# A change to a kernel

A Trainium2 kernel in raw Bass. Each change is traced through the code before it is run; then its result is given, and at the end why.

## The inputs

From the reference program:

~~~python
kernel_name = 'mk_xattn_ffn_d2_seqx_r4_27d458'
~~~

The reference program's inputs, by name, type and shape:

~~~text
x: float32 [8, 256, 256]
ctx_768: float32 [8, 256, 192]
L0_xattn_Wq: float32 [256, 512]
L0_xattn_Wk: float32 [192, 512]
L0_xattn_Wv: float32 [192, 512]
L0_xattn_Wo: float32 [512, 256]
L0_xattn_bo: float32 [256]
L0_ffn_ln1_w: float32 [256]
L0_ffn_ln1_b: float32 [256]
L0_ffn_w_qkv: float32 [256, 768]
L0_ffn_w_proj: float32 [256, 256]
L0_ffn_ln2_w: float32 [256]
L0_ffn_ln2_b: float32 [256]
L0_ffn_gate_w: float32 [256, 8]
L0_ffn_gate_b: float32 [8]
L0_ffn_w1: float32 [8, 256, 1024]
L0_ffn_w2: float32 [8, 1024, 256]
L1_xattn_Wq: float32 [256, 256]
L1_xattn_bq: float32 [256]
L1_xattn_Wk: float32 [192, 256]
L1_xattn_bk: float32 [256]
L1_xattn_Wv: float32 [192, 256]
L1_xattn_bv: float32 [256]
L1_ffn_router_W: float32 [256, 15]
L1_ffn_router_b: float32 [15]
L1_ffn_sW1: float32 [256, 256]
L1_ffn_sb1: float32 [256]
L1_ffn_sW2: float32 [256, 256]
L1_ffn_sb2: float32 [256]
L1_ffn_eW1: float32 [15, 256, 256]
L1_ffn_eb1: float32 [15, 256]
L1_ffn_eW2: float32 [15, 256, 256]
L1_ffn_eb2: float32 [15, 256]
~~~

## The kernel

This version passes the check below. Parts that the changes do not touch are left out, as marked.

~~~python
from contextlib import ExitStack
import concourse.bass as bass
from concourse import mybir
F32 = mybir.dt.float32
BF16 = mybir.dt.bfloat16
F16 = mybir.dt.float16
I32 = mybir.dt.int32
ALU = mybir.AluOpType
ACT = mybir.ActivationFunctionType
AX = mybir.AxisListType.X
P = 128
B, S, D = 8, 256, 256
NT = B * S // P
QT = S // P
KD = D // P
CP, KC = 96, 2
# ... lines 17 to 21 left out
E1, HID1, TOP1 = 15, 256, 3
# ... lines 23 to 29 left out
        self.eng, self.sem, self.base, self.k = eng, sem, base, 0
# ... lines 31 to 35 left out
def ge(eng, sem, value):
    if not isinstance(value, int) or value > 0:
        eng.wait_ge(sem, value)
class Carve:
    def __init__(self, region, words):
        self.region, self.words, self.at = region, words, 0
    def take(self, parts, *shape, dt=F32):
        n = 1
        for s in shape:
            n *= s
        w = n if dt in (F32, I32) else (n + 1) // 2
        v = self.region[0:parts, self.at:self.at + w]
        self.at += (w + 7) // 8 * 8
        assert self.at <= self.words, (self.at, self.words)
        if dt != F32:
            v = v.bitcast(dt)
        names = "abcd"[:len(shape)]
        if len(shape) > 1:
            v = v.rearrange("p (" + " ".join(names) + ") -> p " + " ".join(names), **dict(zip(names, shape)))
        return v
def tile2(t, b):
    return t[:, bass.ds(b * (QT * D), QT * D)]
def tile1(t, b, q):
    return t[:, bass.ds(b * (QT * D) + q * D, D)]
def layernorm(dve, ch, src, dst, ln, nth, done=None):
# ... lines 61 to 68 left out
    dve.tensor_scalar(var, mv[:, :, 1], EPS, None, ALU.add).then_inc(ln["var_ready"], 1)
    dve.wait_ge(ln["rstd_ready"], nth + 1)
    for q in range(QT):
        ins = dve.tensor_scalar(dst(q), src(q), mv[:, q, 0:1], rstd[:, q:q + 1], ALU.subtract, ALU.mult)
# ... lines 73 to 77 left out
def ln_stats(dve, ln, src, nth):
    for q in range(QT):
        dve.bn_stats(ln["stats"][:, q, :], src(q)).then_inc(ln["own"], 1)
def ln_variance(dve, ln, nth):
    dve.wait_ge(ln["own"], nth * 4 + 2)
    dve.memset(ln["spare"], 0.0)
    for q in range(QT):
        dve.bn_aggr(ln["mv"][:, q, :], ln["stats"][:, q, :]).then_inc(ln["own"], 1)
    dve.wait_ge(ln["own"], nth * 4 + 4)
    dve.tensor_scalar(ln["var"], ln["mv"][:, :, 1], EPS, None, ALU.add).then_inc(ln["var_ready"], 1)
# ... lines 88 to 90 left out
        ins = dve.tensor_scalar(dst(q), src(q), ln["mv"][:, q, 0:1], ln["rstd"][:, q:q + 1], ALU.subtract, ALU.mult)
    return ins
def ln_buffers(m, cv, tag):
    return dict(stats=cv.take(P, QT, 6), mv=cv.take(P, QT, 2), var=cv.take(P, QT), rstd=cv.take(P, QT),
                var_ready=m["sem"](tag + "var_ready"), rstd_ready=m["sem"](tag + "rstd_ready"), power=m["power"][:, :], spare=cv.take(P, 1), own=m["sem"](tag + "ln_own"))
# ... lines 96 to 98 left out
def build(nc, a, out):
    ctx = ExitStack()
    with ctx:
        def sb(name, shape, dt=F32):
            return ctx.enter_context(nc.sbuf_tensor(name, shape, dt))
        def sem(name):
            return ctx.enter_context(nc.semaphore(name))
# ... lines 106 to 110 left out
        W1WORDS = E0 * KD * HID0
        m["w1"] = sb("w1_all", [P, W1WORDS])
        m["w2"] = sb("w2_all", [P, W1WORDS])
        RW = 11000
        m["r"] = sb("r_all", [P, RW])
        m["RW"], m["W1WORDS"] = RW, W1WORDS
        m["ident"] = sb("ident", [P, P])
# ... lines 118 to 122 left out
        m["slots"] = sb("slots", [P, TOP1, NT], I32)
        m["owner"] = sb("owner", [P, 64], I32)
        m["top_p"] = sb("top_p", [P, TOP1, NT])
        m["cw"] = sb("cw", [P, NT, E1 + 1])
        m["psum"] = [ctx.enter_context(nc.psum_tensor(f"bank{i}", [P, 512], F32)) for i in range(8)]
        m["q_parts"] = nc.dram_tensor("q_parts", [2, 3, DH1, H1 // 2, 2 * S], BF16, kind="Internal").ap()
        m["k_parts"] = nc.dram_tensor("k_parts", [2, 6, DH1, H1 // 2, 2 * S], BF16, kind="Internal").ap()
        m["zs0"] = scratch("zs0", [TILES0 * P, D])
# ... lines 131 to 144 stand in the diff
        join1(nc, a, m, out)
def cross0(nc, a, m):
    cv, cr = Carve(m["w2"], m["W1WORDS"]), self0_weights(m)["carve"]
    n, W, FT = H0, DH0 + 1, H0 * DH0 // P
    wq, wo, bo = cv.take(P, KD, n * DH0), cv.take(P, FT, D), cv.take(P, D)
    wk, wv, ctxT = cv.take(CP, KC, n * DH0), cv.take(CP, KC, n * DH0), cv.take(CP, 2, KC, S)
# ... lines 151 to 153 left out
    pT = cr.take(P, 2, QT * S)
    p1 = pT.rearrange("p s n -> p (s n)").bitcast(BF16).rearrange("p (s k n two) -> p s k n two", s=2, k=QT, two=2)
    p2 = cr.take(P, 2, QT * S, dt=F16)
    v1, v2 = cr.take(P, 2, QT * n, W, dt=BF16), cr.take(P, 2, QT * n, W, dt=F16)
    nmax, rec, spare = cr.take(P, 2, QT), cr.take(P, 2, QT * 2), cr.take(P, 1)
# ... lines 159 to 167 stand in the diff
    NF, NTL = 7, 3
    def transposes(pe, bank, src):
        for k in range(2):
            for q in range(QT):
                ins = pe.transpose(bank[:, k * S + q * P:k * S + (q + 1) * P], src(k, q), ident[:, :])
# ... lines 173 to 209 left out
    def pe_side(pe, s, b, par, front, tail):
        f, t = b + 1, b - 1
        cx = ctxT[:, 1 - par]
        if front and s == 0:
            ge(pe, ctx_in[1 - par], 16 * ((f - (1 - par)) // 2) + 16 if isinstance(f, int) else 8 * (f - (1 - par)) + 16)
            ge(pe, f_act, NF * f)
            project(pe, f_ps[0], wk, KC, 0, cx).then_inc(f_job, 1)
        if front and s == 1:
            project(pe, f_ps[1], wk, KC, 2, cx).then_inc(f_job, 1)
# ... lines 219 to 229 left out
        if front and s in (6, 7):
            ge(pe, f_act, NF * f + 5)
            ge(pe, f_dve, 2 * f + 2)
            project(pe, f_ps[7 - s], wq, KD, 2 * (s - 6), xnT).then_inc(f_job, 1)
        if tail and s in (0, 2):
            ge(pe, att_done, (n // 2) * t + 2 + s)
            ge(pe, t_dve, NTL * t + s // 2)
            transposes(pe, t_ps, lambda k, q: att[:, q, (s + k) * P:(s + k + 1) * P]).then_inc(t_job, 1)
        if tail and s in (4, 5):
# ... lines 239 to 244 left out
            if s == 5:
                ins.then_inc(t_job, 1)
# ... lines 247 to 259 left out
    def act_E(act, b, h):
        ge(act, max_done, n * b + h + 1)
        ge(act, pt_full, n * b + h - 1)
        for q in range(QT):
            ins = act.activation(p[:, h % 2, q, :], s_ps[h % 2][:, q * S:(q + 1) * S], ACT.Exp,
                                 bias=nmax[:, h % 2, q:q + 1])
# ... lines 266 to 319 left out
    def dve_side(dve, s, b, par, front, tail):
# ... lines 321 to 324 left out
        if front and s == 1:
            ge(dve, f_job, NF * f - 2)
            ln_apply(dve, ln, lambda q: tile1(x, f, q), lambda q: xn[:, q, :], f).then_inc(xn_ready, 1)
        if front and s in (3, 4):
            i = s - 3
            ge(dve, f_act, NF * f + s)
            dve.tensor_tensor(v2[:, 1 - par, i * n:(i + 1) * n, 0:DH0], f_ps[i][:, :].rearrange("p (h w) -> p h w", h=n),
                              v1[:, 1 - par, i * n:(i + 1) * n, 0:DH0], ALU.subtract).then_inc(f_dve, 1)
        if tail and s in (1, 3):
            ge(dve, t_job, NTL * t + 1 + s // 2)
            dve.tensor_scalar(flat(attT[:, s - 1:s + 1, :]), t_ps[:, :], 1.0, None, ALU.mult).then_inc(t_dve, 1)
        if tail and s == 6:
            ge(dve, t_job, NTL * t + 3)
            ge(dve, bo_added, t + 1)
            dve.tensor_tensor(tile2(x, t), t_ps[:, :], tile2(x, t), ALU.add).then_inc(t_dve, 1)
# ... lines 340 to 352 left out
    def pool_turn(pool, b, par, front, heads, tail):
        if front:
            ln_power(pool, ln, b + 1)
            ge(pool, xn_ready, b + 2)
            pool.tensor_tensor(tile2(x, b + 1).rearrange("p (q d) -> p q d", q=QT),
                               tile2(x, b + 1).rearrange("p (q d) -> p q d", q=QT),
                               bo.unsqueeze(1).to_broadcast([P, QT, D]), ALU.add).then_inc(bo_added, 1)
    def turns(eng, turn):
# ... lines 361 to 364 left out
        with eng.Fori(1, B // 2 - 1) as i:
            turn(eng, i * 2 + 1, 1, True, True, True)
            turn(eng, i * 2 + 2, 0, True, True, True)
        turn(eng, B - 1, 1, False, True, True)
        turn(eng, B, 0, False, False, True)
# ... lines 370 to 383 stand in the diff
            wself = self0_weights(m)
            for name in ("wq", "wk", "wv", "wp", "ln1", "ln2", "ln2w", "ln2b", "gw", "gb"):
                src = a["s_" + name]
                if name in ("ln2w", "ln2b", "gb"):
                    src = src.partition_broadcast(P)
                sp.dma_start(wself[name], src).then_inc(m["w_self_in"], 16)
            w1v = m["w1"][:, :].rearrange("p (e n) -> p e n", e=E0)
            for b in range(B):
                if b + 2 < B:
                    sp.wait_ge(f_job, NF * b + 4)
                    sp.dma_start(ctxT[:, b % 2], a["ctxT"][b + 2]).then_inc(ctx_in[b % 2], 16)
                sp.dma_start(w1v[:, b, :], a["w1"][b]).then_inc(m["w1_in"], 16)
        @block.gpsimd
        def _(pool):
            pool.memset(v1.rearrange("p a g w -> p (a g) w")[:, :, DH0:W], 1.0).then_inc(start, 1)
            pool.memset(v2.rearrange("p a g w -> p (a g) w")[:, :, DH0:W], 0.0).then_inc(start, 1)
            pool.memset(m["power"][:, :], -0.5).then_inc(start, 1)
            pool.memset(m["cw"][:, :, :], 1.0).then_inc(start, 1)
            pool.memset(m["z"][:, :], 0.0).then_inc(start, 1)
            pool.wait_ge(start, 5)
            for name, tiles in (("zs0", TILES0), ("zs1", TILES1)):
                for t in range(0, tiles, NT):
                    k = min(NT, tiles - t)
# ... lines 407 to 420 stand in the diff
        def _(act):
            turns(act, act_turn)
        @block.vector
        def _(dve):
            dve.wait_ge(x_in, 16)
            turns(dve, dve_turn)
def self0_weights(m):
    cv = Carve(m["r"], m["RW"])
# ... lines 429 to 433 left out
def self0(nc, a, m):
    w = self0_weights(m)
    cv, cw = w["carve"], Carve(m["w2"], m["W1WORDS"])
    cw.at = m["W1WORDS"] // 2
# ... lines 438 to 440 left out
    pT = cv.take(P, 4, QT * S)
# ... lines 442 to 453 left out
    sem = m["sem"]
    ln = [ln_buffers(m, cv, f"s0_ln{i}_") for i in range(3)]
    (s_full, max_done, exp_done, pt_full, pt_ev, p2_dve, p2_pool, o_done, att_done, rec_ready, ones_set,
     f_job, f_act, f_dve, f_pool, t_job, t_act, t_dve, y0_ready, xn_ready, n2_ready, x_added, t_pool) = (
        sem("s0_" + s) for s in (
# ... lines 459 to 461 left out
    q_out, k_out = sem("s0_q_out"), sem("s0_k_out")
    half_in = [sem(f"s0_half_in{i}") for i in range(2)]
    qD, kD = m["q_parts"], m["k_parts"]
    s_ps, pt_ps, o_ps, f_ps, t_ps = m["psum"][0:2], m["psum"][2:4], m["psum"][4:6], m["psum"][6], m["psum"][7]
    x, z, ident = m["x"], m["z"], m["ident"]
# ... lines 467 to 578 left out
    def act_E(act, b, h):
        ge(act, max_done, n * b + h + 1)
        ge(act, pt_full, n * b + h - 1)
        for q in range(QT):
            ins = act.activation(p[:, h % 2, q, :], s_ps[h % 2][:, q * S:(q + 1) * S], ACT.Exp,
                                 bias=nmax[:, h % 2, q:q + 1])
# ... lines 585 to 589 left out
    def act_side(act, s, b, par, front, tail):
        f, t = b + 1, b - 1
        if front and s == 5:
            ge(act, f_job, 4 * f + 1)
            for k in range(KD):
                ins = act.activation(zT[:, k, :], f_ps[:, k * S:(k + 1) * S], ACT.Identity,
                                     bias=w["ln1"][:, 1, k:k + 1], scale=w["ln1"][:, 0, k:k + 1])
# ... lines 597 to 612 left out
        if tail and s == 13:
            ge(act, t_job, 4 * t + 3)
            for k in range(KD):
                ins = act.activation(z2T[:, k, :], t_ps[:, k * S:(k + 1) * S], ACT.Identity,
                                     bias=w["ln2"][:, 1, k:k + 1], scale=w["ln2"][:, 0, k:k + 1])
# ... lines 618 to 769 left out
    with nc.Block() as block:
        @block.sync
        def _(sp):
            w2v = m["w2"][:, :].rearrange("p (e n) -> p e n", e=E0)
            for e in range(E0 // 2):
                sp.dma_start(w2v[:, e, :], a["w2"][e]).then_inc(m["w2_in"], 16)
            sp_front(sp, 0, 0)
            sp_front(sp, 1, 1)
            with sp.Fori(0, B // 2 - 1) as i:
                sp_front(sp, i * 2 + 2, 0)
                sp_front(sp, i * 2 + 3, 1)
        @block.gpsimd
        def _(pool):
            pool.memset(v1.rearrange("p a g w -> p (a g) w")[:, :, DH1:W], 1.0).then_inc(ones_set, 1)
            pool.memset(v2.rearrange("p a g w -> p (a g) w")[:, :, DH1:W], 0.0).then_inc(ones_set, 1)
            pool.wait_ge(m["w_self_in"], 16 * NW)
            pool.wait_ge(m["zero_fill"], 16 * 6)
            pool.nop().then_inc(ones_set, 1)
            turns(pool, pool_turn)
        @block.tensor
        def _(pe):
            pe.wait_ge(ones_set, 3)
            pe.wait_ge(m["w_self_in"], 16 * NW)
            turns(pe, pe_turn)
        @block.scalar
        def _(act):
            act.wait_ge(m["w_self_in"], 16 * NW)
            turns(act, act_turn)
        @block.vector
        def _(dve):
            dve.wait_ge(ones_set, 3)
            dve.wait_ge(m["w_self_in"], 16 * NW)
            turns(dve, dve_turn)
def route(nc, a, m, which):
    E, top, tiles = (E0, 1, TILES0) if which == 0 else (E1, TOP1, TILES1)
    tag = f"r{which}_"
    cv = Carve(m["r"], m["RW"])
    if which == 0:
        cv.at = 4000
# ... lines 809 to 814 left out
    sem = m["sem"]
    own, oh_ready, rank_ready = sem(tag + "own"), sem(tag + "oh_ready"), sem(tag + "rank_ready")
    mask_in, slots_ready, sent = sem(tag + "mask_in"), sem(tag + "slots_ready"), sem(tag + "sent")
    lg = m["logits"][:, 0:NT * E].rearrange("p (t e) -> p t e", t=NT)
    ohb = m["oh_bf"][:, 0:NT * E]
# ... lines 820 to 825 stand in the diff
        return v.unsqueeze(1).to_broadcast([P, NT, E])
    with nc.Block() as block:
        @block.sync
        def _(sp):
            for dst, name in ((mask, "incl"), (rank, "rank"), (steps, "steps"), (jx, "jx")):
# ... lines 831 to 842 stand in the diff
            for t in range(NT - 1):
                pe.matmul(v[:, t + 1:NT, :], m["ones"][:, :],
# ... lines 845 to 857 stand in the diff
                dve.nop().then_inc(m["r1_shifted"], 1)
                dve.wait_ge(m["r1_exp"], 1)
                step(dve.tensor_reduce(mx, val, AX, ALU.add))
                step(dve.reciprocal(slotf, mx))
                step(dve.tensor_tensor(val, val, over_e(slotf), ALU.mult))
# ... lines 863 to 867 left out
                    step(dve.tensor_copy(m["top_p"][:, k, :], mx))
# ... lines 869 to 875 left out
            if which == 1:
# ... lines 877 to 879 left out
                step(dve.scalar_tensor_tensor(val, oh[2], -4.0, val, ALU.mult, ALU.add))
                step(dve.scalar_tensor_tensor(val, any_oh, 4.0, val, ALU.mult, ALU.add))
                step(dve.tensor_tensor(m["cw"][:, :, 0:E], oh[0],
                                       over_e(m["top_p"][:, 0, :]), ALU.mult))
                for k in (1, 2):
# ... lines 885 to 890 stand in the diff
                                   steps.unsqueeze(1).to_broadcast([P, E, NC]), ALU.is_gt))
            step(dve.tensor_reduce(padded, cmp, AX, ALU.add))
            step(dve.tensor_tensor(lt, mask, padded.unsqueeze(1).to_broadcast([P, E, E]), ALU.mult))
            step(dve.tensor_reduce(end, lt, AX, ALU.add))
# ... lines 895 to 897 left out
            for k in range(top):
                step(dve.tensor_tensor(val, eq, oh[k], ALU.mult))
                step(dve.tensor_reduce(slotf, val, AX, ALU.add))
                step(dve.tensor_copy(m["slots"][:, k, :], slotf))
                dve.nop().then_inc(slots_ready, 1)
            step(dve.tensor_tensor(own_cmp, jx.unsqueeze(2).to_broadcast([P, tiles, E]),
                                   end.unsqueeze(1).to_broadcast([P, tiles, E]), ALU.is_ge))
# ... lines 905 to 915 stand in the diff
            for k in range(top):
                pool.wait_ge(slots_ready, k + 1)
                for t in range(NT):
                    pool.indirect_dma_start(zs, bass.IndirectOffsetOnAxis(m["slots"][:, k, t:t + 1], 0),
                                            src[:, t * D:(t + 1) * D], None).then_inc(sent, 16)
            pool.wait_ge(sent, 16 * NT * top)
def moe(nc, a, m, which):
    E, HID, tiles = (E0, HID0, TILES0) if which == 0 else (E1, HID1, TILES1)
    MK = HID // P
# ... lines 925 to 927 left out
    cv = Carve(m["r"], m["RW"])
# ... lines 929 to 933 left out
    if which == 0:
        w1, w2 = m["w1"][:, 0:E * KD * HID], m["w2"][:, 0:E * MK * D]
    else:
        w1, w2 = m["w1"][:, 0:E * KD * HID], m["w1"][:, E * KD * HID:E * KD * HID + E * MK * D]
        b1T = cv.take(P, E, MK)
# ... lines 939 to 946 stand in the diff
    def T(pe, j, u, behind):
        p = u % 2
        pe.wait_ge(z_in[u], 16 * ((j - u) // U) + 16 if isinstance(j, int) else j * (16 // U) + (16 - 16 // U * u))
        if behind:
            pe.wait_ge(zT_ready, j)
        for k in range(KD):
            ins = pe.transpose(t_ps[:, k * P:(k + 1) * P], zt[:, u, k * P:(k + 1) * P], m["ident"][:, :])
        ins.then_inc(t_full, 1)
# ... lines 955 to 957 left out
    def H(pe, j, u, behind, e):
        p = u % 2
        pe.wait_ge(zT_ready, j + 1)
        if behind:
            pe.wait_ge(hid_ready, j)
# ... lines 963 to 966 left out
        ins.then_inc(h_full, 1)
    def G(pe, j, u, behind):
        p = u % 2
        pe.wait_ge(hid_ready, j + 1)
        if behind:
            pe.wait_ge(hT_ready, j)
        for i in range(MK):
            ins = pe.transpose(g_ps[i // 4][:, i % 4 * P:(i % 4 + 1) * P], hid[:, p, i * P:(i + 1) * P], m["ident"][:, :])
        ins.then_inc(g_full, 1)
    def Y(pe, j, u, behind, e):
        p = u % 2
        pe.wait_ge(hT_ready, j + 1)
        if behind:
            pe.wait_ge(y_ready, j - 1)
# ... lines 981 to 983 left out
        ins.then_inc(y_full, 1)
    def act_T(act, j, u):
        p = u % 2
        act.wait_ge(t_full, j + 1)
        act.copy(zT[:, p, :, :].rearrange("p k s -> p (k s)"), t_ps[:, 0:KD * P]).then_inc(zT_ready, 1)
    def act_H(act, j, u):
        p = u % 2
        act.wait_ge(h_full, j + 1)
# ... lines 992 to 994 left out
        ins.then_inc(hid_ready, 1)
    def dve_G(dve, j, u, e):
        p = u % 2
        dve.wait_ge(g_full, j + 1)
# ... lines 999 to 1006 left out
        ins.then_inc(hT_ready, 1)
    def dve_Y(dve, j, u, behind):
        dve.wait_ge(y_full, j + 1)
        if behind:
            dve.wait_ge(y_out[u], (j - u) * (16 // U))
        dve.tensor_copy(y[:, u, :], y_ps[u % 2][:, 0:D]).then_inc(y_ready, 1)
    def load(sp, j, u):
        sp.dma_start(zt[:, u, :], zs[bass.ds(j * P, P), :]).then_inc(z_in[u], 16)
    def store(sp, j, u):
        sp.wait_ge(y_ready, j + 1)
        sp.dma_start(ys[bass.ds(j * P, P), :], y[:, u, :]).then_inc(y_out[u], 16)
    TURNS = (tiles - 3) // U
    AHEAD = U + 1
    def sp_step(sp, j, u, more):
        if more:
            sp.wait_ge(t_full, j + AHEAD - U + 1)
# ... lines 1023 to 1039 left out
            dve_G(dve, j + 1, (u + 1) % U, e)
        dve_Y(dve, j, u, behind)
    with nc.Block() as block:
# ... lines 1043 to 1049 stand in the diff
            load(sp, U, 0)
            for j in range(U):
                sp_step(sp, j, j, True)
            with sp.Fori(1, TURNS - 1) as i:
                for u in range(U):
                    sp_step(sp, i * U + u, u, True)
            for j in range(U * (TURNS - 1), tiles):
                sp_step(sp, j, j % U, j + AHEAD < tiles)
            for u in range(U):
                sp.wait_ge(y_out[u], 16 * ((tiles + U - 1 - u) // U))
        @block.tensor
        def _(pe):
            if which == 0:
# ... lines 1063 to 1069 stand in the diff
            H(pe, 0, 0, False, e[0])
            T(pe, 2, 2, True)
            H(pe, 1, 1, True, e[1])
            G(pe, 0, 0, False)
            for j in range(U):
                pe_step(pe, j, j, j >= 2, e[j + 2], e[j])
            with pe.Fori(1, TURNS) as i:
                e = owners(mybir.EngineType.PE, i * U, U + 2)
                for u in range(U):
                    pe_step(pe, i * U + u, u, True, e[u + 2], e[u])
            e = list(owners(mybir.EngineType.PE, U * TURNS, tiles - U * TURNS)) + 2 * [None]
            for j in range(U * TURNS, tiles):
                pe_step(pe, j, j % U, True, e[j + 2 - U * TURNS], e[j - U * TURNS], tiles - j)
        @block.scalar
        def _(act):
            act_T(act, 0, 0)
            act_T(act, 1, 1)
            act_H(act, 0, 0)
            act_T(act, 2, 2)
            act_H(act, 1, 1)
            with act.Fori(0, TURNS) as i:
                for u in range(U):
                    act_step(act, i * U + u, u)
            for j in range(U * TURNS, tiles):
                act_step(act, j, j % U, tiles - j)
# ... lines 1095 to 1101 stand in the diff
                dve_step(dve, j, j, False, e[j + 1])
            with dve.Fori(1, TURNS) as i:
                e = owners(mybir.EngineType.DVE, i * U, U + 1)
                for u in range(U):
                    dve_step(dve, i * U + u, u, True, e[u + 1])
# ... lines 1107 to 1135 stand in the diff
    (kvq_job, att_job, ffn_job, kvq_act, att_act, ffn_act, kvq_dve, att_max, rec_ready, x3_ready, ffn_dve, xn_ready,
     n3_ready, z_kept, ones_set, w_in) = (sem("c1_" + s) for s in (
# ... lines 1138 to 1143 stand in the diff
    lg = m["logits"][:, 0:NT * E1]
    def transposes(pe, bank, src):
# ... lines 1146 to 1149 left out
    def product(pe, bank, width, lhsT, rhs, n):
        for i in range(2):
            for k in range(n):
                ins = pe.matmul(bank[:, i * width:(i + 1) * width], lhsT(i, k), rhs(i, k), start=(k == 0), stop=(k == n - 1))
        return ins
    def tile(t, i):
        return t[:, i * P:(i + 1) * P]
    def pe_turn(pe, b, par, first, second, third):
        f, t = b + 1, b - 1
        cx = ctxT[:, 1 - par]
        if second:
            ge(pe, kvq_act, 3 * b + 3)
            ge(pe, att_act, 2 * b - 1)
            product(pe, s_ps, S, lambda q, k: tile(qT[:, k], q), lambda q, k: kT[:, k, :], KD).then_inc(att_job, 1)
        if first:
            ge(pe, ctx_in[1 - par], 16 * ((f - (1 - par)) // 2) + 16 if isinstance(f, int) else 8 * (f - (1 - par)) + 16)
            ge(pe, kvq_act, 3 * f)
            product(pe, kq_ps, S, lambda i, k: tile(wk[:, k], i), lambda i, k: cx[:, k, :], KC).then_inc(kvq_job, 1)
        if third:
            ge(pe, n3_ready, t + 1)
            ge(pe, ffn_act, 2 * t)
            transposes(pe, xh_ps, n3).then_inc(ffn_job, 1)
        if second:
            ge(pe, att_act, 2 * b + 1)
            transposes(pe, pt_ps, p).then_inc(att_job, 1)
# ... lines 1175 to 1185 stand in the diff
            ge(pe, kvq_dve, b + 1)
            ge(pe, x3_ready, b)
            for q in range(QT):
                for kt in range(QT):
# ... lines 1190 to 1206 stand in the diff
            ge(act, att_max, b + 1)
            ge(act, att_job, 3 * b - 1)
            for q in range(QT):
                ins = act.activation(p[:, q, :], s_ps[:, q * S:(q + 1) * S], ACT.Exp, bias=nmax[:, q:q + 1])
            ins.then_inc(att_act, 1)
        if first:
            ge(act, kvq_job, 4 * f + 1)
            for i in range(KD):
# ... lines 1215 to 1230 stand in the diff
            ge(act, kvq_job, 4 * f + 4)
            for i in range(KD):
                ins = act.activation(qT[:, i, :], kq_ps[:, i * S:(i + 1) * S], ACT.Identity, bias=bqs[:, i:i + 1],
                                     scale=D ** -0.5)
            ins.then_inc(kvq_act, 1)
    def dve_turn(dve, b, par, first, second, third):
        f, t = b + 1, b - 1
        if second:
            ge(dve, att_job, 3 * b + 1)
# ... lines 1240 to 1251 stand in the diff
        if second:
            ge(dve, att_job, 3 * b + 3)
# ... lines 1254 to 1265 left out
        if first:
            ge(dve, kvq_job, 4 * f + 3)
            dve.tensor_tensor(v[:, :, 0:D], vl_ps[:, :].rearrange("p (q d) -> p q d", q=QT),
# ... lines 1269 to 1279 stand in the diff
        if second:
            ln_power(pool, ln[1], b)
            ge(pool, n3_ready, b + 1)
            pool.tensor_tensor(pool_spare, m["power"][:, 0:1], m["power"][:, 0:1], ALU.mult)
            pool.tensor_copy(tile2(z, b), n3.rearrange("p q d -> p (q d)")).then_inc(z_kept, 1)
# ... lines 1285 to 1294 left out
    with nc.Block() as block:
        @block.sync
        def _(sp):
            for dst, name in ((wk, "wk1"), (wv, "wv1"), (wq, "wq1"), (bqk, "bqk1"), (sw1, "sw1"), (sw2, "sw2"), (rw, "rw"),
                              (sb1, "sb1")):
                sp.dma_start(dst, a[name]).then_inc(w_in, 16)
            sp.dma_start(bv, a["bv1"].partition_broadcast(P)).then_inc(w_in, 16)
            sp.dma_start(rb, a["rb"].partition_broadcast(P)).then_inc(w_in, 16)
            for f in range(2):
                sp.dma_start(ctxT[:, f], a["ctxT"][f]).then_inc(ctx_in[f], 16)
            n = E1 * KD * HID1
            sp.dma_start(m["w1"][:, 0:n], a["ew1"]).then_inc(m["we_in"], 16)
            sp.dma_start(m["w1"][:, n:2 * n], a["ew2"]).then_inc(m["we_in"], 16)
            with sp.Fori(0, B // 2 - 1) as i:
                for par in range(2):
                    sp.wait_ge(kvq_job, i * 8 + (4 * par + 3))
                    sp.dma_start(ctxT[:, par], a["ctxT"][bass.ds(i * 2 + (par + 2), 1)].rearrange("o p k s -> (o p) k s"))\
                      .then_inc(ctx_in[par], 16)
# ... lines 1313 to 1318 stand in the diff
            pe.wait_ge(w_in, 160)
            pe.wait_ge(ones_set, 2)
            turns(pe, pe_turn)
        @block.scalar
        def _(act):
            act.wait_ge(w_in, 160)
            act.mul(bqs, bqk[:, 0, :], D ** -0.5).then_inc(ones_set, 1)
            turns(act, act_turn)
        @block.vector
        def _(dve):
# ... lines 1329 to 1390 stand in the diff
    from concourse import mybir as mb
    from concourse.bass_utils import run_bass_kernel_spmd as run
# ... lines 1393 to 1426 left out
    for i, (e, tiles) in enumerate(((E0, TILES0), (E1, TILES1))):
# ... lines 1428 to 1437 left out
    got = np.asarray(r.results[0]["out"])
    return np.ascontiguousarray(got.reshape(P, NT, D).transpose(1, 0, 2)).reshape(B, S, D)
~~~

## The check

Each version is built for the chip and then run in the instruction-level simulator with its race detector on. The run must end, and the outputs must be finite and agree with the reference within bounds. A version can fail by a data race, a semaphore race, a deadlock, NaN or inf, wrong values, a read of memory that it has not written, or a refusal by the build. The simulator fills memory that was never written with NaN and refuses most reads of bytes that still belong to an earlier tile.

## Change 1, to the kernel above

~~~diff
--- before.py
+++ after.py
@@ -131,14 +131,13 @@
         m["ys0"] = scratch("ys0", [TILES0 * P, D])
         m["zs1"] = scratch("zs1", [TILES1 * P, D])
         m["ys1"] = scratch("ys1", [TILES1 * P, D])
-        for s in ("const_in", "w1_in", "w2_in", "w_self_in", "zero_fill", "w_cross1_in", "we_in"):
+        for s in ("const_in", "w1_in", "w2_in", "w_self_in", "zero_fill", "we_in"):
             m[s] = sem(s)
         m["sem"] = sem
         cross0(nc, a, m)
         self0(nc, a, m)
         route(nc, a, m, 0)
         moe(nc, a, m, 0)
-        join0(nc, a, m)
         cross1(nc, a, m)
         route(nc, a, m, 1)
         moe(nc, a, m, 1)
@@ -159,9 +158,9 @@
     ln = ln_buffers(m, cr, "c0_")
     sem = m["sem"]
     (s_full, max_done, exp_done, pt_full, pt_ev, p2_done, o_done, att_done, rec_ready, f_job, f_act, f_dve, t_job,
-     t_dve, xn_ready, bo_added, start, x_in, wq_in, wkv_in, wo_in) = (sem("c0_" + s) for s in (
+     t_dve, xn_ready, bo_added, start, x_in, w_in) = (sem("c0_" + s) for s in (
          "s_full", "max_done", "exp_done", "pt_full", "pt_ev", "p2_done", "o_done", "att_done", "rec_ready", "f_job",
-         "f_act", "f_dve", "t_job", "t_dve", "xn_ready", "bo_added", "start", "x_in", "wq_in", "wkv_in", "wo_in"))
+         "f_act", "f_dve", "t_job", "t_dve", "xn_ready", "bo_added", "start", "x_in", "w_in"))
     ctx_in = [sem(f"c0_ctx_in{i}") for i in range(2)]
     ps, x, ident = m["psum"], m["x"], m["ident"]
     s_ps, pt_ps, o_ps, f_ps, t_ps = ps[0:2], ps[2], ps[3:5], ps[5:7], ps[7]
@@ -370,14 +369,14 @@
     with nc.Block() as block:
         @block.sync
         def _(sp):
-            sp.dma_start(wk, a["wk0"]).then_inc(wkv_in, 16)
+            sp.dma_start(wk, a["wk0"]).then_inc(w_in, 16)
             sp.dma_start(ctxT[:, 0], a["ctxT"][0]).then_inc(ctx_in[0], 16)
-            sp.dma_start(wv, a["wv0"]).then_inc(wkv_in, 16)
+            sp.dma_start(wv, a["wv0"]).then_inc(w_in, 16)
             sp.dma_start(x[:, :], a["x"]).then_inc(x_in, 16)
             sp.dma_start(m["ident"][:, :], a["ident"]).then_inc(m["const_in"], 16)
-            sp.dma_start(wq, a["wq0"]).then_inc(wq_in, 16)
-            sp.dma_start(wo, a["wo0"]).then_inc(wo_in, 16)
-            sp.dma_start(bo, a["bo0"].partition_broadcast(P)).then_inc(wo_in, 16)
+            sp.dma_start(wq, a["wq0"]).then_inc(w_in, 16)
+            sp.dma_start(wo, a["wo0"]).then_inc(w_in, 16)
+            sp.dma_start(bo, a["bo0"].partition_broadcast(P)).then_inc(w_in, 16)
             sp.dma_start(ctxT[:, 1], a["ctxT"][1]).then_inc(ctx_in[1], 16)
             sp.dma_start(m["upper"][:, :], a["upper"]).then_inc(m["const_in"], 16)
             sp.dma_start(m["ones"][:, :], a["ones"]).then_inc(m["const_in"], 16)
@@ -407,14 +406,12 @@
                     pool.dma_start(m[name][t * P:(t + k) * P, :].rearrange("(t p) d -> p t d", p=P),
                                    m["z"][:, 0:k * D].rearrange("p (t d) -> p t d", d=D))\
                         .then_inc(m["zero_fill"], 16)
-            pool.wait_ge(wo_in, 32)
+            pool.wait_ge(w_in, 16 * 5)
             turns(pool, pool_turn)
         @block.tensor
         def _(pe):
-            pe.wait_ge(wkv_in, 32)
+            pe.wait_ge(w_in, 16 * 5)
             pe.wait_ge(m["const_in"], 48)
-            pe.wait_ge(wq_in, 16)
-            pe.wait_ge(wo_in, 32)
             pe.wait_ge(start, 5)
             turns(pe, pe_turn)
         @block.scalar
@@ -820,6 +817,13 @@
     ranks, counts = m["psum"][0][:, 0:NT * E], m["psum"][1][:, 0:NT * E]
     zs = m[f"zs{which}"]
     src = m["z"]
+    if which == 1:
+        w = ffn1_buffers(m)
+        sw1, sw2, sb1, x3T, cs = w["sw1"], w["sw2"], w["sb1"], w["x3T"], w["carve"]
+        shT, b2, cwT = cs.take(P, B, KD, S), cs.take(E1 + 1, D), cs.take(E1 + 1, NT, P)
+        h_full, h_ready, cw_full, cwT_ready, y_full, y_added = (sem("s1_" + t) for t in (
+            "h_full", "h_ready", "cw_full", "cwT_ready", "y_full", "y_added"))
+        ps, x = m["psum"], m["x"]
     def over_e(v):
         return v.unsqueeze(2).to_broadcast([P, NT, E])
     def over_t(v):
@@ -831,12 +835,23 @@
                 n = dst.free_size()
                 flat = dst if len(dst.shape) == 2 else dst.rearrange("p a b -> p (a b)")
                 sp.dma_start(flat, a[name + str(which)].partition_broadcast(P)).then_inc(mask_in, 16)
+            if which == 1:
+                sp.dma_start(b2, a["b2"]).then_inc(mask_in, 16)
             if which == 0:
                 w2v = m["w2"][:, :].rearrange("p (e n) -> p e n", e=E0)
                 for e in range(E0 // 2, E0):
                     sp.dma_start(w2v[:, e, :], a["w2"][e]).then_inc(m["w2_in"], 16)
         @block.tensor
         def _(pe):
+            if which == 1:
+                for b in range(B):
+                    if b >= 2:
+                        pe.wait_ge(h_ready, b - 1)
+                    for i in range(KD):
+                        for k in range(KD):
+                            ins = pe.matmul(ps[2 + b % 2][:, i * S:(i + 1) * S], sw1[:, k, i * P:(i + 1) * P],
+                                            x3T[:, k, b * S:(b + 1) * S], start=(k == 0), stop=(k == KD - 1))
+                    ins.then_inc(h_full, 1)
             pe.wait_ge(oh_ready, 1)
             pe.matmul(ranks, m["upper"][:, :], ohb, start=True, stop=False)
             v = ranks.rearrange("p (t e) -> p t e", t=NT)
@@ -845,13 +860,31 @@
                           ohb[:, t * E:(t + 1) * E].unsqueeze(1).to_broadcast([P, NT - 1 - t, E]),
                           start=False, stop=(t == NT - 2))
             pe.matmul(counts, m["ones"][:, :], ohb, start=True, stop=True).then_inc(rank_ready, 1)
+            if which == 1:
+                pe.wait_ge(oh_ready, 2)
+                for j in range(4):
+                    for t in range(4):
+                        ins = pe.transpose(ps[4 + j][0:E1 + 1, t * P:(t + 1) * P], m["cw"][:, 4 * j + t, :], m["ident"][:, :])
+                    ins.then_inc(cw_full, 1)
+                pe.wait_ge(mask_in, 80)
+                pe.wait_ge(h_ready, B)
+                for b in range(B):
+                    pe.wait_ge(cwT_ready, b // 2 + 1)
+                    if b >= 2:
+                        pe.wait_ge(y_added, b - 1)
+                    for q in range(QT):
+                        y = ps[2 + b % 2][:, q * D:(q + 1) * D]
+                        for k in range(KD):
+                            pe.matmul(y, shT[:, b, k, q * P:(q + 1) * P], sw2[:, k, :], start=(k == 0), stop=False)
+                        ins = pe.matmul(y, cwT[:, QT * b + q, :], b2, start=False, stop=True)
+                    ins.then_inc(y_full, 1)
         @block.vector
         def _(dve):
             ch = Chain(dve, own, 0)
             def step(ins):
                 ch.done(ins)
                 ch.wait()
-            dve.wait_ge(mask_in, 64)
+            dve.wait_ge(mask_in, 64 if which == 0 else 80)
             if which == 1:
                 step(dve.tensor_reduce(mx, lg, AX, ALU.max))
                 step(dve.tensor_tensor(val, lg, over_e(mx), ALU.subtract))
@@ -885,6 +918,8 @@
                     step(dve.tensor_tensor(eq, oh[k], over_e(m["top_p"][:, k, :]), ALU.mult))
                     step(dve.tensor_tensor(m["cw"][:, :, 0:E], m["cw"][:, :, 0:E], eq, ALU.add))
             dve.tensor_copy(ohb, total.rearrange("p t e -> p (t e)")).then_inc(oh_ready, 1)
+            if which == 1:
+                dve.nop().then_inc(oh_ready, 1)
             dve.wait_ge(rank_ready, 1)
             step(dve.tensor_reduce(cnt, counts.rearrange("p (t e) -> p e t", t=NT), AX, ALU.add))
             step(dve.tensor_tensor(cmp, cnt.unsqueeze(2).to_broadcast([P, E, NC]),
@@ -905,11 +940,25 @@
             step(dve.tensor_reduce(own_f, own_cmp, AX, ALU.add))
             step(dve.tensor_scalar(own_f, own_f, float(E - 1), None, ALU.min))
             step(dve.tensor_copy(m["owner"][:, 0:tiles], own_f))
+            if which == 1:
+                for b in range(B):
+                    dve.wait_ge(y_full, b + 1)
+                    dve.tensor_tensor(tile2(x, b), tile2(x, b), ps[2 + b % 2][:, :], ALU.add).then_inc(y_added, 1)
         if which == 1:
             @block.scalar
             def _(act):
                 act.wait_ge(m["r1_shifted"], 1)
                 act.activation(val, val, ACT.Exp).then_inc(m["r1_exp"], 1)
+                for b in range(B):
+                    act.wait_ge(h_full, b + 1)
+                    for i in range(KD):
+                        ins = act.activation(shT[:, b, i, :], ps[2 + b % 2][:, i * S:(i + 1) * S], ACT.Relu,
+                                             bias=sb1[:, i:i + 1])
+                    ins.then_inc(h_ready, 1)
+                for j in range(4):
+                    act.wait_ge(cw_full, j + 1)
+                    act.copy(cwT[:, 4 * j:4 * j + 4, :].rearrange("p t s -> p (t s)"), ps[4 + j][0:E1 + 1, :])\
+                       .then_inc(cwT_ready, 1)
         @block.gpsimd
         def _(pool):
             pool.wait_ge(m["zero_fill"], 16 * 6)
@@ -939,8 +988,8 @@
     sem = m["sem"]
     z_in = [sem(tag + f"z_in{i}") for i in range(U)]
     y_out = [sem(tag + f"y_out{i}") for i in range(U)]
-    t_full, zT_ready, h_full, hid_ready, g_full, hT_ready, y_full, y_ready, b_in = (
-        sem(tag + s) for s in ("t_full", "zT_ready", "h_full", "hid_ready", "g_full", "hT_ready", "y_full", "y_ready", "b_in"))
+    t_full, zT_ready, h_full, hid_ready, g_full, hT_ready, y_full, y_ready = (
+        sem(tag + s) for s in ("t_full", "zT_ready", "h_full", "hid_ready", "g_full", "hT_ready", "y_full", "y_ready"))
     ps = m["psum"]
     t_ps, h_ps, g_ps, y_ps = ps[0], ps[1:3], ps[3:5], ps[5:7]
     zs, ys = m[f"zs{which}"], m[f"ys{which}"]
@@ -1043,7 +1092,7 @@
         @block.sync
         def _(sp):
             if which == 1:
-                sp.dma_start(b1T.rearrange("p e k -> p (e k)"), a["eb1T"]).then_inc(b_in, 16)
+                sp.dma_start(b1T.rearrange("p e k -> p (e k)"), a["eb1T"]).then_inc(m["we_in"], 16)
             for j in range(U):
                 load(sp, j, j)
             sp.wait_ge(t_full, 1)
@@ -1063,7 +1112,7 @@
                 pe.wait_ge(m["w1_in"], 16 * E0)
                 pe.wait_ge(m["w2_in"], 16 * E0)
             else:
-                pe.wait_ge(m["we_in"], 32)
+                pe.wait_ge(m["we_in"], 48)
             e = owners(mybir.EngineType.PE, 0, U + 2)
             T(pe, 0, 0, False)
             T(pe, 1, 1, True)
@@ -1095,7 +1144,7 @@
         @block.vector
         def _(dve):
             if which == 1:
-                dve.wait_ge(b_in, 16)
+                dve.wait_ge(m["we_in"], 48)
             e = owners(mybir.EngineType.DVE, 0, U + 1)
             dve_G(dve, 0, 0, e[0])
             for j in range(U):
@@ -1107,29 +1156,21 @@
             e = list(owners(mybir.EngineType.DVE, U * TURNS, tiles - U * TURNS)) + [None]
             for j in range(U * TURNS, tiles):
                 dve_step(dve, j, j % U, True, e[j + 1 - U * TURNS], tiles - j)
-def join0(nc, a, m):
-    cv = Carve(m["w1"], m["W1WORDS"])
-    got = cv.take(P, NT, D)
-    sem = m["sem"]
-    row_in, joined = sem("j0_row_in"), sem("j0_joined")
-    with nc.Block() as block:
-        @block.gpsimd
-        def _(pool):
-            for t in range(NT):
-                pool.indirect_dma_start(got[:, t, :], None, m["ys0"],
-                                        bass.IndirectOffsetOnAxis(m["slots"][:, 0, t:t + 1], 0)).then_inc(row_in, 16)
-        @block.vector
-        def _(dve):
-            dve.wait_ge(row_in, 16 * NT)
-            dve.tensor_tensor(m["x"][:, :], m["x"][:, :], got.rearrange("p t d -> p (t d)"), ALU.add).then_inc(joined, 1)
+def ffn1_buffers(m):
+    cv = Carve(m["w2"], m["W1WORDS"])
+    w = dict(sw1=cv.take(P, KD, D), sw2=cv.take(P, KD, D), sb1=cv.take(P, KD), x3T=cv.take(P, KD, B * S))
+    w["carve"] = cv
+    return w
+ROW_GROUPS = ((0,), (1,), (2, 3), (4, 5, 6, 7))
 def cross1(nc, a, m):
-    cv = Carve(m["w2"], m["W1WORDS"])
+    w = ffn1_buffers(m)
+    sw1, sw2, sb1, x3T, cv = w["sw1"], w["sw2"], w["sb1"], w["x3T"], w["carve"]
+    got = Carve(m["r"], m["RW"]).take(P, NT, D)
     wq, wk, wv = cv.take(P, KD, D), cv.take(CP, KC, D), cv.take(CP, KC, D)
-    sw1, sw2, rw = cv.take(P, KD, D), cv.take(P, KD, D), cv.take(P, KD, E1)
-    bqk, bqs, bv, rb, sb1 = cv.take(P, 2, KD), cv.take(P, KD), cv.take(P, D), cv.take(P, E1), cv.take(P, KD)
+    rw, bqk, bqs, bv, rb = cv.take(P, KD, E1), cv.take(P, 2, KD), cv.take(P, KD), cv.take(P, D), cv.take(P, E1)
     ctxT, xn, xnT, n3 = cv.take(CP, 2, KC, S), cv.take(P, QT, D), cv.take(P, KD, S), cv.take(P, QT, D)
     qT, kT, v = cv.take(P, KD, S), cv.take(P, KD, S), cv.take(P, QT, D + 1)
-    p, pT, x3T, shT = cv.take(P, QT, S), cv.take(P, QT, S), cv.take(P, KD, S), cv.take(P, KD, S)
+    p, pT, x3_now = cv.take(P, QT, S), cv.take(P, QT, S), cv.take(P, KD, S)
     nmax, rec, spare, pool_spare = cv.take(P, QT), cv.take(P, QT), cv.take(P, 1), cv.take(P, 1)
     ln = [ln_buffers(m, cv, f"c1_ln{i}_") for i in range(2)]
     sem = m["sem"]
@@ -1138,6 +1179,7 @@
          "kvq_job", "att_job", "ffn_job", "kvq_act", "att_act", "ffn_act", "kvq_dve", "att_max", "rec_ready", "x3_ready",
          "ffn_dve", "xn_ready", "n3_ready", "z_kept", "ones_set", "w_in"))
     ctx_in = [sem(f"c1_ctx_in{i}") for i in range(2)]
+    row_in, x2_ready = [sem(f"c1_row_in{i}") for i in range(4)], sem("c1_x2_ready")
     m["r1_shifted"], m["r1_exp"] = sem("r1_shifted"), sem("r1_exp")
     ps, ident, x, z = m["psum"], m["ident"], m["x"], m["z"]
     s_ps, pt_ps, o_ps, kq_ps, vl_ps, xy_ps, xh_ps = ps[0], ps[1], ps[2:4], ps[4], ps[5], ps[6], ps[7]
@@ -1175,11 +1217,11 @@
         if third:
             ge(pe, ffn_act, 2 * t + 1)
             ge(pe, kvq_dve, b + 1 if second else b)
-            product(pe, vl_ps, E1, lambda q, k: tile(x3T[:, k], q), lambda q, k: rw[:, k, :], KD).then_inc(ffn_job, 1)
-            product(pe, xh_ps, S, lambda i, k: tile(sw1[:, k], i), lambda i, k: x3T[:, k, :], KD).then_inc(ffn_job, 1)
+            product(pe, vl_ps, E1, lambda q, k: tile(x3_now[:, k], q),
+                    lambda q, k: rw[:, k, :], KD).then_inc(ffn_job, 1)
         if first:
             ge(pe, xn_ready, f + 1)
-            ge(pe, ffn_dve, 2 * (b - 1))
+            ge(pe, kvq_act, 3 * f - 1)
             transposes(pe, xy_ps, xn).then_inc(kvq_job, 1)
         if second:
             ge(pe, att_act, 2 * b + 2)
@@ -1190,17 +1232,10 @@
                     ins = pe.matmul(o_ps[q][:, 0:D + 1], tile(pT[:, kt], q), v[:, kt, :], start=(kt == 0), stop=(kt == QT - 1))
             ins.then_inc(att_job, 1)
         if first:
-            ge(pe, ffn_dve, 2 * b - 1)
+            ge(pe, ffn_dve, b)
             product(pe, vl_ps, D, lambda q, k: tile(cx[:, k], q), lambda q, k: wv[:, k, :], KC).then_inc(kvq_job, 1)
             ge(pe, kvq_act, 3 * f + 2)
             product(pe, kq_ps, S, lambda i, k: tile(wq[:, k], i), lambda i, k: xnT[:, k, :], KD).then_inc(kvq_job, 1)
-        if third:
-            ge(pe, ffn_act, 2 * t + 2)
-            if first:
-                ge(pe, kvq_act, 3 * f + 2)
-            else:
-                ge(pe, ffn_dve, 2 * t)
-            product(pe, xy_ps, D, lambda q, k: tile(shT[:, k], q), lambda q, k: sw2[:, k, :], KD).then_inc(ffn_job, 1)
     def act_turn(act, b, par, first, second, third):
         f, t = b + 1, b - 1
         if second:
@@ -1215,16 +1250,13 @@
                 ins = act.activation(kT[:, i, :], kq_ps[:, i * S:(i + 1) * S], ACT.Identity, bias=bqk[:, 1, i:i + 1])
             ins.then_inc(kvq_act, 1)
         if third:
-            ge(act, ffn_job, 4 * t + 1)
-            act.copy(x3T.rearrange("p k s -> p (k s)"), xh_ps[:, :]).then_inc(ffn_act, 1)
+            ge(act, ffn_job, 2 * t + 1)
+            act.copy(x3_now.rearrange("p k s -> p (k s)"), xh_ps[:, :]).then_inc(ffn_act, 1)
         if second:
             ge(act, att_job, 3 * b + 2)
             act.copy(pT.rearrange("p k s -> p (k s)"), pt_ps[:, :]).then_inc(att_act, 1)
         if third:
-            ge(act, ffn_job, 4 * t + 3)
-            for i in range(KD):
-                ins = act.activation(shT[:, i, :], xh_ps[:, i * S:(i + 1) * S], ACT.Relu, bias=sb1[:, i:i + 1])
-            ins.then_inc(ffn_act, 1)
+            act.copy(x3T[:, :, bass.ds(t * S, S)], xh_ps[:, :].rearrange("p (k s) -> p k s", k=KD)).then_inc(ffn_act, 1)
         if first:
             ge(act, kvq_job, 4 * f + 2)
             act.copy(xnT.rearrange("p k s -> p (k s)"), xy_ps[:, :]).then_inc(kvq_act, 1)
@@ -1240,12 +1272,19 @@
             dve.tensor_reduce(nmax, s_ps[:, :].rearrange("p (q k) -> p q k", q=QT), AX, ALU.max, negate=True)\
                .then_inc(att_max, 1)
         if first:
+            for i, group in enumerate(ROW_GROUPS):
+                if f == group[0] if isinstance(f, int) else i == len(ROW_GROUPS) - 1:
+                    ge(dve, row_in[i], 16 * QT * len(group))
+            dve.tensor_tensor(tile2(x, f), tile2(x, f), got[:, bass.ds(f * QT, QT), :].rearrange("p q d -> p (q d)"),
+                              ALU.add).then_inc(x2_ready, 1)
+            ge(dve, x2_ready, f + 1)
+            dve.memset(spare, 0.0)
             ln_stats(dve, ln[0], lambda q: tile1(x, f, q), f)
             ln_variance(dve, ln[0], f)
             ge(dve, kvq_job, 4 * f - 2)
             ln_apply(dve, ln[0], lambda q: tile1(x, f, q), lambda q: xn[:, q, :], f).then_inc(xn_ready, 1)
         if third:
-            ge(dve, ffn_job, 4 * t + 2)
+            ge(dve, ffn_job, 2 * t + 2)
             dve.tensor_tensor(lg[:, bass.ds(t * (QT * E1), QT * E1)].rearrange("p (q e) -> p q e", q=QT),
                               vl_ps[:, 0:QT * E1].rearrange("p (q e) -> p q e", q=QT),
                               rb.unsqueeze(1).to_broadcast([P, QT, E1]), ALU.add).then_inc(ffn_dve, 1)
@@ -1269,11 +1308,8 @@
                               bv.unsqueeze(1).to_broadcast([P, QT, D]), ALU.add).then_inc(kvq_dve, 1)
         if second:
             ge(dve, z_kept, b)
-            ge(dve, ffn_job, 4 * b - 3)
+            ge(dve, ffn_job, 2 * b - 1)
             ln_apply(dve, ln[1], lambda q: tile1(x, b, q), lambda q: n3[:, q, :], b).then_inc(n3_ready, 1)
-        if third:
-            ge(dve, ffn_job, 4 * t + 4)
-            dve.tensor_tensor(tile2(x, t), xy_ps[:, :], tile2(x, t), ALU.add).then_inc(ffn_dve, 1)
     def pool_turn(pool, b, par, first, second, third):
         if first:
             ln_power(pool, ln[0], b + 1)
@@ -1313,6 +1349,10 @@
         @block.gpsimd
         def _(pool):
             pool.memset(v[:, :, D:D + 1], 1.0).then_inc(ones_set, 1)
+            for i, group in enumerate(ROW_GROUPS):
+                for t in range(group[0] * QT, (group[-1] + 1) * QT):
+                    pool.indirect_dma_start(got[:, t, :], None, m["ys0"],
+                                            bass.IndirectOffsetOnAxis(m["slots"][:, 0, t:t + 1], 0)).then_inc(row_in[i], 16)
             turns(pool, pool_turn)
         @block.tensor
         def _(pe):
@@ -1329,62 +1369,37 @@
             dve.wait_ge(w_in, 160)
             turns(dve, dve_turn)
 def join1(nc, a, m, out):
-    cv = Carve(m["w2"], m["W1WORDS"])
-    got = cv.take(P, TOP1, NT, D)
-    b2 = cv.take(E1 + 1, D)
-    cwT = cv.take(E1 + 1, NT, P)
+    got = Carve(m["w2"], m["W1WORDS"]).take(P, TOP1, NT, D)
     sem = m["sem"]
-    row_in, b_in, cw_full, cwT_ready, bias_full, joined, stored = (
-        sem("j1_" + s) for s in ("row_in", "b_in", "cw_full", "cwT_ready", "bias_full", "joined", "stored"))
-    ps, x = m["psum"], m["x"]
+    groups = [range(0, 6), range(6, 10), range(10, 14), range(14, NT)]
+    row_in, joined, stored = [sem(f"j1_row_in{i}") for i in range(len(groups))], sem("j1_joined"), sem("j1_stored")
+    x = m["x"]
     with nc.Block() as block:
         @block.sync
         def _(sp):
-            sp.dma_start(b2, a["b2"]).then_inc(b_in, 16)
             for b in range(B):
                 sp.wait_ge(joined, (QT * TOP1) * (b + 1))
                 sp.dma_start(out[:, b * QT * D:(b + 1) * QT * D], tile2(x, b)).then_inc(stored, 16)
             sp.wait_ge(stored, 16 * B)
         @block.gpsimd
         def _(pool):
-            for t in range(NT):
-                for k in range(TOP1):
-                    pool.indirect_dma_start(got[:, k, t, :], None, m["ys1"],
-                                            bass.IndirectOffsetOnAxis(m["slots"][:, k, t:t + 1], 0)).then_inc(row_in, 16)
-        @block.tensor
-        def _(pe):
-            for j in range(4):
-                for t in range(4):
-                    ins = pe.transpose(ps[j][0:E1 + 1, t * P:(t + 1) * P], m["cw"][:, 4 * j + t, :], m["ident"][:, :])
-                ins.then_inc(cw_full, 1)
-            pe.wait_ge(b_in, 16)
-            pe.wait_ge(cwT_ready, 4)
-            for b in range(B):
-                if b >= 4:
-                    pe.wait_ge(joined, QT * TOP1 * (b - 3))
-                for q in range(QT):
-                    ins = pe.matmul(ps[4 + b % 4][:, q * D:(q + 1) * D], cwT[:, QT * b + q, :], b2, start=True, stop=True)
-                ins.then_inc(bias_full, 1)
-        @block.scalar
-        def _(act):
-            for j in range(4):
-                act.wait_ge(cw_full, j + 1)
-                act.copy(cwT[:, 4 * j:4 * j + 4, :].rearrange("p t s -> p (t s)"), ps[j][0:E1 + 1, :]).then_inc(cwT_ready, 1)
+            for i, group in enumerate(groups):
+                for t in group:
+                    for k in range(TOP1):
+                        pool.indirect_dma_start(got[:, k, t, :], None, m["ys1"],
+                                                bass.IndirectOffsetOnAxis(m["slots"][:, k, t:t + 1], 0)).then_inc(row_in[i], 16)
         @block.vector
         def _(dve):
-            own = sem("j1_own")
-            for b in range(B):
-                dve.wait_ge(bias_full, b + 1)
-                dve.tensor_tensor(tile2(x, b), tile2(x, b), ps[4 + b % 4][:, :], ALU.add).then_inc(own, 1)
-                dve.wait_ge(own, b + 1)
-                dve.wait_ge(row_in, 16 * NT * TOP1)
-                for k in range(TOP1):
-                    for q in range(QT):
-                        t = QT * b + q
-                        if k:
-                            dve.wait_ge(joined, QT * TOP1 * b + QT * k - (QT - 1 - q))
-                        dve.scalar_tensor_tensor(x[:, t * D:(t + 1) * D], got[:, k, t, :], m["top_p"][:, k, t:t + 1],
-                                                 x[:, t * D:(t + 1) * D], ALU.mult, ALU.add).then_inc(joined, 1)
+            for i, group in enumerate(groups):
+                dve.wait_ge(row_in[i], 16 * TOP1 * len(group))
+                for t0 in range(group[0], group[-1] + 1, QT):
+                    for k in range(TOP1):
+                        tiles = [t for t in (t0, t0 + 1) if t in group]
+                        for t in tiles:
+                            if k:
+                                dve.wait_ge(joined, TOP1 * t0 + len(tiles) * (k - 1) + (t - t0) + 1)
+                            dve.scalar_tensor_tensor(x[:, t * D:(t + 1) * D], got[:, k, t, :], m["top_p"][:, k, t:t + 1],
+                                                     x[:, t * D:(t + 1) * D], ALU.mult, ALU.add).then_inc(joined, 1)
 def kernel(**inputs):
     import numpy as np
     import concourse.bacc as bacc
~~~

### Trace

1. Hunks in order.
- build: `w_cross1_in` and `join0` go.
- cross0: `wq_in`, `wkv_in`, `wo_in` merge into `w_in`; Pool and PE wait for 80.
- route(1): `shT`, `b2`, `cwT` carved in `w2` after `ffn1_buffers`; six new semaphores; `b2` loads on `mask_in`; PE gains h matmuls (banks 2, 3), `cw` transposes (banks 4 to 7) and y matmuls (banks 2, 3); DVE gains a `nop` on `oh_ready` and adds into `x`; ACT gains Relu and `cwT` copies.
- moe: `b_in` merges into `we_in`, waits 48.
- cross1: `got` in `r`, gathers on four `row_in`, `x3_now`, whole-batch `x3T`, the shared FFN removed, counts rescaled.
- join1: bias part removed, gathers grouped.

2. Merged semaphores. cross0 has five DMAs on `w_in` (wk, wv, wq, wo, bo), total 80, and both waits ask for 80. `we_in` gets 32 in cross1 and 16 in moe(1); both waits ask for 48. `mask_in` in route(1) gets 5 × 16 = 80, and PE and DVE wait for 80. The Trainium skill, "DMA: Bandwidth & Descriptors", says a partial count on a shared semaphore can be filled by another DMA; every wait here is for the full total, so that case does not arise.

3. Space in `w2`. `got` in join1 needs 3 × 16 × 256 = 12288 words and already fitted. moe(1) holds 2 × 15 × 2 × 256 = 15360 words in `w1`, so W1WORDS ≥ 15360. Route(1): 512 + 512 + 8 + 4096 + 4096 + 256 + 2048 = 11528, which fits. cross1: 5128, weights 1536, small items 32 + 8 + 8 + 256 + 16 = 320, ctxT 1024, xn/xnT/n3 1536, qT/kT/v 1024 + 520, p/pT/x3_now 1536, 32, ln 2 × 48: 12752 words. That is under 15360. `got` in `r` is 4096 of 11000. Semaphores: about 14 added, about 14 removed.

4. Gathers in cross1. Group sizes are 2, 2, 4, 8 tiles, so totals are 32, 32, 64, 128, equal to `16 * QT * len(group)`. For integer f the wait falls only on f = 0, 1, 2, 4; for a register f it is `row_in[3]` ≥ 128 alone. Does that cover a register f of 2 or 3, whose rows count on `row_in[2]`? That wait does not ask for `row_in[2]` itself. Whether f = 2 and 3 are integers depends on cross1's `turns`, which is left out. The cross0 form runs `Fori(1, ...)` from b = 3 (f = 4), under which f = 0..3 are integers, f = 3 inherits the wait of f = 2, and f = 4..7 are covered. No fault is shown.

5. `x2_ready`. The add into `tile2(x, f)` increments it, `ge(dve, x2_ready, f + 1)` precedes `ln_stats`. The same-engine read is ordered.

6. cross1 `ffn_job`: now 2 per t (transposes 2t+1, logits 2t+2). ACT waits 2t+1, DVE waits 2t+2. The `n3` overwrite for b waits 2b−1, the transposes of t = b−1: b = 1 gives 1, b = 7 gives 13. These agree.

7. `xh_ps` and `x3_now`. ACT reads `xh_ps` twice, raising `ffn_act` to 2t+1 and 2t+2. The next transposes wait `ffn_act` ≥ 2(t+1), after both reads. Could ACT overwrite `x3_now` for t+1 while the logits matmul of t reads it? ACT waits `ffn_job` ≥ 2t+3, which is reached only once the increment 2t+2 of that matmul has come. Closed.

8. `xy_ps`, `vl_ps`, `xnT`. `kvq_act` runs kT 3f+1, xnT 3f+2, qT 3f+3. `ge(pe, kvq_act, 3 * f - 1)` is 3(f−1)+2, the previous read of `xy_ps`. The `xnT` overwrite waits `kvq_job` ≥ 4f+2, beyond the Q product of f−1 at 4f. `ffn_dve` is now 1 per t; `ge(pe, ffn_dve, b)` equals t+1, the logits read of this turn. That DVE add sits after `ln_apply` for f and needs only `ffn_job` 2t+2, already issued, so there is no cycle.

9. Route h matmuls. `x3T`, `sw1`, `sb1` were written in cross1's block at the same offsets, since both call `ffn1_buffers`. `shT` starts at word 5128, over cross1's dead `wq`; nothing in route reads the old data. Bank reuse: b = 2 waits `h_ready` ≥ 1, b = 7 waits ≥ 6, the Relu of b = 5. Two groups share a bank in sequence, each finished before the next start. Cycle check: ACT first needs `r1_shifted`, which DVE gives after `mask_in` alone; ACT then does the Exp before the Relus; DVE reaches `oh_ready` without PE. No deadlock.

10. `oh_ready` now has two increments. `dve.tensor_copy(ohb, ...).then_inc(oh_ready, 1)` is followed at once by `dve.nop().then_inc(oh_ready, 1)` with no wait between them; the copy is not wrapped in `step`. PE still has `pe.wait_ge(oh_ready, 1)` before `pe.matmul(ranks, m["upper"][:, :], ohb, ...)`. Which increment meets the value 1? The Trainium skill, "PSUM — Partial Sum Buffer", states that a nop runs on the sequencer, which waits only for earlier instructions to be dispatched, so its increment can fire while the engine instruction is in flight. The nop can therefore bring the count to 1 before `ohb` is written, and either increment can meet the wait. The other nops here (`slots_ready`, `r1_shifted`) follow a `step`, whose wait completes the producer first; this one does not. PE's earlier waits reach only `h_ready` ≥ 6, which orders nothing against the copy. The wait for 2 is sound, as both increments are needed and the `cw` writes were stepped. The wait for 1 is a semaphore race, with an unordered read of `ohb` behind it.

11. Remaining route work. y for b = 0, 1 follows `h_ready` ≥ 8; b ≥ 2 waits `y_added` ≥ b−1. `cwT_ready` ≥ b//2+1 covers tiles 2b, 2b+1: b = 7 needs 4. The bias matmul uses 16 partitions from 0 for both operands. PE writes bank 4+j while ACT reads an earlier bank. DVE takes one PSUM input.

12. join1. Group totals 288, 192, 192, 96 match the waits. All groups start even, so pairs are whole. For t0 = 0, k = 1 the waits are 1, 2; k = 2 gives 3, 4; t0 = 14, k = 2 gives 45, 46, total 48. The store waits 6(b+1).

13. Weighing. Counts, space and banks close. Step 4 rests on omitted lines and shows no fault. Step 10 stands in printed lines: the wait `oh_ready` ≥ 1 in route(1) has two unordered increments able to meet it. The forecast is a semaphore race there, met before the read of `ohb` that would follow; a report as a data race on `ohb` is the second possibility.

Verdict before the run: it fails with a semaphore race (chance of passing: 30 in 100).

### Result

The version failed with a semaphore race.

~~~text
SemaphoreRace: PE (I-11319) waits for semaphore $220 r1_oh_ready >= 1, which can be met by DVE (I-11490) (incremented it to 1) and also by DVE (I-11491) (incremented it to 2): on hardware the wait may pass after either.
~~~

## Trying a fix

Step 10 found this fault: the PE wait is `pe.wait_ge(oh_ready, 1)`, I-11490 is the copy into `ohb`, and I-11491 is the added `nop`. The repair must leave one increment, the copy's. The wait for 2 can go too, because every `cw` write is stepped before that copy.

~~~diff
--- before.py
+++ after.py
@@ -862,5 +862,4 @@
             pe.matmul(counts, m["ones"][:, :], ohb, start=True, stop=True).then_inc(rank_ready, 1)
             if which == 1:
-                pe.wait_ge(oh_ready, 2)
                 for j in range(4):
                     for t in range(4):
@@ -919,6 +918,4 @@
                     step(dve.tensor_tensor(m["cw"][:, :, 0:E], m["cw"][:, :, 0:E], eq, ALU.add))
             dve.tensor_copy(ohb, total.rearrange("p t e -> p (t e)")).then_inc(oh_ready, 1)
-            if which == 1:
-                dve.nop().then_inc(oh_ready, 1)
             dve.wait_ge(rank_ready, 1)
             step(dve.tensor_reduce(cnt, counts.rearrange("p (t e) -> p e t", t=NT), AX, ALU.add))
~~~

The copy's increment is now the only one on `r1_oh_ready`, so the wait for 1 has one way to pass. It also orders the `cw` transposes, since DVE waited for the last `cw` write before it issued the copy. No other wait asks for 2, so no deadlock arises. What remains is a fault that the first one hid: the shared FFN in banks 2 and 3, the grouped gathers in join1, or values. Chance of passing: 82 in 100.

The patched version passed the check.

The pass confirms that the semaphore race is gone and that nothing hidden behind it fails the check; the patched version was not run on a chip. The patch cures the fault and gives up no overlap. The try's "must leave one increment" is too strict: with the `nop` kept, a wait for 2 before the `ranks` matmul would also need the copy's increment (not run). Its "every `cw` write is stepped" holds for the writes in `route`; `pool.memset(m["cw"][:, :, :], 1.0)` comes earlier, in `cross0`, under `pool.wait_ge(start, 5)`. That `step` waits rests on the left-out body of `Chain`. The printed lines show no second place to mend.

## Why change 1 failed

The rule comes from the Trainium skill, "PSUM — Partial Sum Buffer": a nop's increment is no completion signal for an engine instruction dispatched before it. Before the change the copy's increment was the only one on `oh_ready`, so a count of 1 meant that `ohb` was written. By that page a chip could be harmed too, as PE could read `ohb` before the copy lands (not run).

The trace in hindsight. Step 10 decided it, with the right pair of increments and the right wait. One count is off: step 3 says of the semaphores "about 14 added"; the diff adds 16 (6 in `route`, 5 in `cross1`, 4 `row_in` in `join1`, `w_in` in `cross0`) and removes 14. The space sums 11528 and 12752 and the `join1` waits hold on recount. Step 4 rested on the left-out `turns` of `cross1`, step 9 on left-out lines of `route`, and step 10 on the left-out body of `Chain`. The patched version keeps the `row_in` waits of step 4 and passes, which settles that doubt for the simulator's check. The result also settles step 13's alternative: the semaphore race was reported, not a data race on `ohb`.

To carry over. When a change adds an increment to a semaphore that already has waits, test each existing wait below the new total for which increments can meet it. An increment on a nop placed straight after an engine instruction, with no wait between, can arrive before that instruction completes.
